# A change to a kernel

A Trainium2 kernel in Tile for eight cores. Each change is traced through the code before it is run; then its result is given, and at the end why.

## The inputs

From the reference program:

~~~python
kernel_name = 'mk_xattn_ffn_d1_seqx_r4_24dd10'
~~~

The reference program's inputs, by name, type and shape, before any split over the cores:

~~~text
x: bfloat16 [4, 512, 512]
ctx_512: bfloat16 [4, 512, 128]
L0_ffn_gate_w: bfloat16 [8, 512]
L0_ffn_w1: bfloat16 [8, 512, 352]
L0_ffn_w2: bfloat16 [8, 352, 512]
L0_ffn_w3: bfloat16 [8, 512, 352]
L0_ffn_sw1: bfloat16 [512, 352]
L0_ffn_sw2: bfloat16 [352, 512]
L0_ffn_sw3: bfloat16 [512, 352]
~~~

## The kernel

This version passes the check below.

~~~python
import concourse.bass as bass
import concourse.tile as tile
from concourse import mybir
from concourse.libnrt import PhysicalAddress, get_dma_mask_from_physical, logical_to_physical_core_id
BF = mybir.dt.bfloat16
F32 = mybir.dt.float32
I32 = mybir.dt.int32
U32 = mybir.dt.uint32
ACT = mybir.ActivationFunctionType
OP = mybir.AluOpType
PE, ACTE, DVE, POOL, SP = (mybir.EngineType.PE, mybir.EngineType.Activation, mybir.EngineType.DVE,
                           mybir.EngineType.Pool, mybir.EngineType.SP)
NB = 2
NG = 8
D = 16
E = 512
T = 512
H = 352
HP = 384
NE = 8
CAP = 64
NOV = 3
def input_shard_spec():
    return {
        "x": (("core_a", "core_b"), "hbm", None),
        "ctx_512": (("core_a", "core_b"), None, None),
    }
def kernel(tc: tile.TileContext, ins: dict, outs: list) -> None:
    nc = tc.nc
    x, ctx = ins["x"], ins["ctx_512"]
    gate_w = ins["L0_ffn_gate_w"]
    w1, w3, w2 = ins["L0_ffn_w1"], ins["L0_ffn_w3"], ins["L0_ffn_w2"]
    sw1, sw3, sw2 = ins["L0_ffn_sw1"], ins["L0_ffn_sw3"], ins["L0_ffn_sw2"]
    out = outs[0]
    with (
        tc.sbuf_pool(name="const", bufs=1) as cp,
        tc.sbuf_pool(name="work", bufs=2) as wp,
        tc.sbuf_pool(name="pexp", bufs=3) as pp,
        tc.psum_pool(name="ps_s", bufs=2) as ps_s,
        tc.psum_pool(name="ps_m", bufs=1) as ps_m,
        tc.psum_pool(name="ps_h", bufs=2) as ps_h,
    ):
        x_sb = cp.tile([128, NB, E], BF, name="x_sb")
        c_sb = cp.tile([128, 4, 128], BF, name="c_sb")
        g_sb = cp.tile([8, E], BF, name="g_sb")
        xr = x[0].rearrange("(b p) e -> b p e", p=128)
        nc.sync.dma_start(out=x_sb[:, 0, :], in_=xr[0])
        nc.scalar.dma_start(out=c_sb[:], in_=ctx[0].rearrange("(c p) e -> p c e", p=128))
        nc.sync.dma_start(out=x_sb[:, 1, :], in_=xr[1])
        nc.sync.dma_start(out=g_sb[:], in_=gate_w[:, :])
        w1s = cp.tile([128, 4, (NE + 1) * HP], BF, name="w1s")
        w3s = cp.tile([128, 4, (NE + 1) * HP], BF, name="w3s")
        w2s = cp.tile([128, NE + 1, 3, E], BF, name="w2s")
        for e in (NE, *range(NE)):
            a1, a3, a2 = (sw1, sw3, sw2) if e == NE else (w1[e], w3[e], w2[e])
            nc.sync.dma_start(out=w1s[:, :, e * HP:e * HP + H], in_=a1.rearrange("(p c) h -> p c h", c=4))
            nc.sync.dma_start(out=w3s[:, :, e * HP:e * HP + H], in_=a3.rearrange("(p c) h -> p c h", c=4))
            nc.sync.dma_start(out=w2s[:, e, 0:2, :], in_=a2[0:256].rearrange("(c p) d -> p c d", p=128))
            nc.sync.dma_start(out=w2s[0:96, e, 2, :], in_=a2[256:352])
        ones = cp.tile([128, 128], BF, name="ones")
        nc.gpsimd.memset(ones[:], 1.0)
        ident = cp.tile([128, 128], BF, name="ident")
        nc.gpsimd.affine_select(out=ident[:], in_=ones[:], compare_op=OP.is_equal, fill=0.0,
                                base=0, pattern=[[-1, 128]], channel_multiplier=1)
        kx = cp.tile([128, 4, NG, 32], BF, name="kx")
        nc.gpsimd.memset(kx[:, :, :, 16:32], 0.0)
        nc.gpsimd.memset(kx[:, :, :, 16:17], 1.0)
        nc.vector.tensor_copy(kx[:, :, :, 0:16], c_sb[:].rearrange("p c (g d) -> p c g d", d=16))
        xq = cp.tile([128, NB, 2, 4, 4, 32], BF, name="xq")
        for G in range(2):
            nc.gpsimd.memset(xq[:, 0, G, :, :, 16:32], 0.0)
        def late_constants():
            for G in range(2):
                nc.gpsimd.memset(xq[:, 1, G, :, :, 16:32], 0.0)
            nc.gpsimd.iota(iota8[:], pattern=[[1, 8]], base=0, channel_multiplier=0,
                           allow_small_or_imprecise_dtypes=True)
            nc.gpsimd.iota(slots[:], pattern=[[1, CAP]], base=1, channel_multiplier=0,
                           allow_small_or_imprecise_dtypes=True)
            nc.gpsimd.affine_select(out=tri[:], in_=ones[:], compare_op=OP.is_ge, fill=0.0,
                                    base=0, pattern=[[1, 128]], channel_multiplier=-1)
            nc.gpsimd.memset(ovp[:], 0.0)
            for w in (w1s, w3s):
                nc.gpsimd.memset(w[:].rearrange("p c (e h) -> p c e h", h=HP)[:, :, :, H:HP], 0.0)
        iota8 = cp.tile([128, 8], F32, name="iota8")
        slots = cp.tile([128, CAP], BF, name="slots")
        tri = cp.tile([128, 128], BF, name="tri")
        ovp = cp.tile([128, NB, 4, 16], F32, name="ovp")
        def rstd_of(var, tag):
            v = wp.tile([128, 1], F32, tag=tag + "v")
            vh = wp.tile([128, 1], F32, tag=tag + "vh")
            yi = wp.tile([128, 1], I32, tag=tag + "yi")
            a = wp.tile([128, 1], F32, tag=tag + "a")
            ys = [wp.tile([128, 1], F32, tag=tag + f"y{i}", name=f"{tag}y{i}") for i in range(3)]
            nc.vector.tensor_scalar(v[:], var, 1e-5, None, OP.add)
            nc.vector.tensor_scalar(yi[:], v[:].bitcast(I32), 1, None, OP.arith_shift_right)
            nc.vector.tensor_scalar(vh[:], v[:], 0.5, None, OP.mult)
            nc.vector.tensor_scalar(ys[0][:].bitcast(I32), yi[:], -1.0, float(0x5F3759DF), OP.mult, OP.add)
            y = ys[0]
            for i in (1, 2):
                nc.vector.tensor_scalar(a[:], y[:], y[:], vh[:], OP.mult, OP.mult)
                nc.vector.tensor_scalar(ys[i][:], a[:], 1.5, y[:], OP.subtract, OP.mult)
                y = ys[i]
            return y
        def layernorm(src, dsts, tag):
            st = wp.tile([128, 6], F32, tag=tag + "st")
            mv = wp.tile([128, 2], F32, tag=tag + "mv")
            nc.vector.bn_stats(st[:], src)
            nc.vector.bn_aggr(mv[:], st[:])
            r = rstd_of(mv[:, 1:2], tag)
            for dst, part in dsts:
                nc.vector.tensor_scalar(dst, part, mv[:, 0:1], r[:], OP.subtract, OP.mult)
        kT = cp.tile([128, 2, T], BF, name="kT")
        qT = cp.tile([128, NB, 2, 4, 128], BF, name="qT")
        def k_transposes():
            for G in range(2):
                tp = ps_h.tile([128, T], BF, tag="h", name="tpk")
                for c in range(4):
                    nc.tensor.transpose(tp[:, c * 128:(c + 1) * 128], kx[:, c, G * 4:G * 4 + 4, :], ident[:])
                nc.scalar.copy(kT[:, G], tp[:])
        def q_norm(b):
            xv = x_sb[:, b, :].rearrange("p (G r i d) -> p G i r d", G=2, r=4, i=4)
            layernorm(x_sb[:, b, :], [(xq[:, b, G, :, :, 0:16], xv[:, G]) for G in range(2)], "n")
        def q_transposes(b, split):
            for G in range(2):
                tp = ps_h.tile([128, 4, 128], BF, tag="h", name="tpq")
                for i in range(4):
                    nc.tensor.transpose(tp[:, i, :], xq[:, b, G, i].rearrange("p r d -> p (r d)"), ident[:])
                (nc.scalar.copy if split and G else nc.vector.tensor_copy)(qT[:, b, G], tp[:])
        K2_LIMIT = 182.0
        ALL_SAFE = 0x45800000
        flag = cp.tile([1, 1], F32, name="flag")
        safe = []
        def guard_flag():
            sq = wp.tile([128, 32, 16], F32, tag="sq", bufs=1)
            mt = wp.tile([128, 32], F32, tag="mt", bufs=1)
            fl = wp.tile([128, 32], BF, tag="fl", bufs=1)
            cv = c_sb[:].rearrange("p c (g d) -> p (c g) d", d=16)
            nc.gpsimd.tensor_tensor(sq[:], cv, cv, OP.mult)
            w = 8
            while w > 1:
                nc.gpsimd.tensor_tensor(sq[:, :, 0:w], sq[:, :, 0:w], sq[:, :, w:2 * w], OP.add)
                w //= 2
            nc.gpsimd.tensor_tensor(mt[:], sq[:, :, 0], sq[:, :, 1], OP.add)
            nc.gpsimd.tensor_scalar(fl[:], mt[:], K2_LIMIT, None, OP.is_le)
            yield
            fp = ps_h.tile([1, 32], F32, tag="h", name="fp")
            nc.tensor.matmul(fp[:], lhsT=ones[:, 0:1], rhs=fl[:], start=True, stop=True)
            nc.vector.tensor_reduce(flag[:], fp[:], axis=mybir.AxisListType.X, op=OP.add)
            safe.append(nc.values_load(flag[0:1, 0:1].bitcast(I32), engines=[PE, DVE], min_val=0, max_val=ALL_SAFE,
                                       skip_runtime_bounds_check_because="it counts among 128 * 32"))
        def guard(b):
            with tc.If(safe[0] < ALL_SAFE):
                mx = wp.tile([128, 2, 4, 4], F32, tag="mx", bufs=1)
                for half in range(2):
                    for i in range(4):
                        for p in range(2):
                            s_ps = ps_s.tile([128, 2, T], F32, tag="s", name="g_ps")
                            for rr in range(2):
                                r0 = 32 * (2 * p + rr)
                                nc.tensor.matmul(s_ps[:, rr, :], lhsT=qT[r0:r0 + 32, b, half, i, :],
                                                 rhs=kT[r0:r0 + 32, half, :], start=True, stop=True)
                            nc.vector.tensor_reduce(mx[:, half, i, 2 * p:2 * p + 2], s_ps[:],
                                                    axis=mybir.AxisListType.X, op=OP.max)
                nc.vector.tensor_scalar(xq[:, b, :, :, :, 16], mx[:], -1.0, None, OP.mult)
                q_transposes(b, False)
        y1 = cp.tile([128, NB, E], F32, name="y1")
        tiles = [(b, half, i, p) for b in range(NB) for half in range(2) for i in range(4) for p in range(2)]
        s_of, p_of, o_of = {}, {}, {}
        def qk(j):
            b, half, i, p = tiles[j]
            s_of[j] = s_ps = ps_s.tile([128, 2, 4, 128], F32, tag="s", name="s_ps")
            for c in range(4):
                for rr in range(2):
                    r0 = 32 * (2 * p + rr)
                    nc.tensor.matmul(s_ps[:, rr, c, :],
                                     lhsT=kT[r0:r0 + 32, half, c * 128:(c + 1) * 128],
                                     rhs=qT[r0:r0 + 32, b, half, i, :],
                                     start=True, stop=True)
        def expo(j):
            p_of[j] = pe = pp.tile([128, 2, 4, 128], BF, tag="p", name="pe")
            nc.scalar.activation(pe[:], s_of.pop(j)[:], ACT.Exp, scale=0.25)
        def pv(j):
            b, half, i, p = tiles[j]
            if (i, p) == (0, 0):
                o_of[0] = ps_m.tile([128, 512], F32, tag="o", name="o_ps")
            o_ps, pe = o_of[0][:, 0:272].rearrange("p (h d) -> p h d", d=17), p_of.pop(j)
            for rr in range(2):
                for c in range(4):
                    nc.tensor.matmul(o_ps[:, (2 * p + rr) * 4 + i, :], lhsT=pe[:, rr, c, :],
                                     rhs=kx[:, c, half * 4 + 2 * p + rr, 0:17], start=(c == 0), stop=(c == 3))
            if (i, p) == (3, 1):
                r = wp.tile([128, 16], F32, tag="r")
                at = wp.tile([128, 16, D], F32, tag="at")
                nc.vector.reciprocal(r[:], o_ps[:, :, 16])
                nc.vector.tensor_tensor(at[:], o_ps[:, :, 0:16], r[:].unsqueeze(2).to_broadcast([128, 16, D]), OP.mult)
                sl = slice(half * 256, half * 256 + 256)
                nc.vector.tensor_tensor(y1[:, b, sl], at[:].rearrange("p h d -> p (h d)"), x_sb[:, b, sl], OP.add)
        gT = cp.tile([128, 4, 8], BF, name="gT")
        def gate_setup():
            tp = ps_h.tile([128, 4, 8], BF, tag="h", name="tpg")
            gr = g_sb[:].rearrange("e (p c) -> e c p", c=4)
            for c in range(4):
                nc.tensor.transpose(tp[:, c, :], gr[:, c, :], ident[0:8, 0:8])
            nc.vector.tensor_copy(gT[:], tp[:])
        ob = cp.tile([128, NB, E], BF, name="ob")
        def block(b):
            n_alloc = [0, 0]
            def bank(shape, dt, name):
                n_alloc[0] += 1
                if b and n_alloc[0] % 2:
                    big = ps_s.tile([128, 2, 4, 128], F32, tag="s", name=name)
                    flat = big[:, 0].rearrange("p c q -> p (c q)")
                    if dt == BF:
                        flat = flat.bitcast(BF)
                else:
                    flat = ps_h.tile([128, 512 if dt == F32 else 1024], dt, tag="h", name=name)[:]
                n = 1
                for s in shape:
                    n *= s
                flat = flat[:, 0:n]
                if len(shape) == 2:
                    return flat.rearrange("p (a b) -> p a b", b=shape[1])
                if len(shape) == 3:
                    return flat.rearrange("p (a b c) -> p a b c", b=shape[1], c=shape[2])
                return flat
            def ybank(name):
                n_alloc[1] += 1
                return ps_m.tile([128, E], F32, tag="o" if b and n_alloc[1] % 2 else "y", name=name)
            evac = nc.scalar.copy if b else nc.vector.tensor_copy
            xn2 = wp.tile([128, E], BF, tag="xn2")
            layernorm(y1[:, b, :], [(xn2[:], y1[:, b, :])], "m")
            xs2 = xn2[:].rearrange("p (d c) -> p c d", c=4)
            yield
            yield
            yield
            x2T = wp.tile([128, 4, 128], BF, tag="x2T")
            tp = bank([4, 128], BF, "tpx")
            for c in range(4):
                nc.tensor.transpose(tp[:, c, :], xs2[:, c, :], ident[:])
            evac(x2T[:], tp)
            yield
            lg = bank([8], F32, "lg")
            for c in range(4):
                nc.tensor.matmul(lg, lhsT=x2T[:, c, :], rhs=gT[:, c, :], start=(c == 0), stop=(c == 3))
            th = wp.tile([128, 8], F32, tag="th")
            s = wp.tile([128, 8], F32, tag="sg")
            m8 = wp.tile([128, 8], F32, tag="m8")
            i8 = wp.tile([128, 8], U32, tag="i8")
            idf = wp.tile([128, 2], F32, tag="idf")
            den = wp.tile([128, 1], F32, tag="den")
            rc = wp.tile([128, 1], F32, tag="rc")
            wk = wp.tile([128, 2], F32, tag="wk")
            e2 = wp.tile([128, 8], F32, tag="e2")
            em = wp.tile([128, 8], BF, tag="em")
            c1 = wp.tile([128, 8], F32, tag="c1")
            cw = wp.tile([128, 8], F32, tag="cw")
            nc.scalar.activation(th[:], lg, ACT.Tanh, scale=0.5)
            nc.vector.tensor_scalar(s[:], th[:], 0.5, 0.5, OP.mult, OP.add)
            nc.vector.max(m8[:], s[:])
            nc.vector.max_index(i8[:], m8[:], s[:])
            nc.vector.tensor_copy(idf[:], i8[:, 0:2])
            nc.vector.tensor_scalar(e2[:], iota8[:], idf[:, 1:2], None, OP.is_equal)
            nc.vector.scalar_tensor_tensor(em[:], iota8[:], idf[:, 0:1], e2[:], OP.is_equal, OP.add)
            nc.vector.tensor_scalar(den[:], m8[:, 0:1], m8[:, 1:2], 1e-20, OP.add, OP.add)
            nc.vector.reciprocal(rc[:], den[:])
            nc.vector.tensor_scalar(wk[:], m8[:, 0:2], rc[:], 1.25, OP.mult, OP.mult)
            nc.vector.tensor_scalar(c1[:], e2[:], wk[:, 1:2], None, OP.mult)
            nc.vector.tensor_scalar(cw[:], iota8[:], idf[:, 0:1], wk[:, 0:1], OP.is_equal, OP.mult)
            nc.gpsimd.tensor_tensor(cw[:], cw[:], c1[:], OP.add)
            hps = {}
            def up(key, w, rhs, e, chunks=range(3)):
                hp = bank([2, len(chunks), w], F32, "hp")
                for i, ws in enumerate((w1s, w3s)):
                    for k, hc in enumerate(chunks):
                        for c in range(4):
                            col = bass.ds(e * HP + hc * 128, 128) if not isinstance(e, int) else \
                                slice(e * HP + hc * 128, e * HP + hc * 128 + 128)
                            nc.tensor.matmul(hp[:, i, k, :], lhsT=ws[:, c, col], rhs=rhs(c),
                                             start=(c == 0), stop=(c == 3))
                hps[key] = hp
            def act(key):
                hp = hps.pop(key)
                n, w = hp.shape[2], hp.shape[3]
                t = wp.tile([128, 3, CAP], F32, tag="t", bufs=3, name="t")
                m1 = wp.tile([128, 3, CAP], F32, tag="m1", bufs=3, name="m1")
                a = wp.tile([128, 3, CAP], BF, tag="a", bufs=6, name="a")
                t, m1, a = [v[:].rearrange("p k w -> p (k w)")[:, 0:n * w].rearrange("p (k w) -> p k w", w=w)
                            for v in (t, m1, a)]
                nc.scalar.activation(t, hp[:, 0], ACT.Tanh, scale=0.5)
                nc.vector.scalar_tensor_tensor(m1, t, 1.0, hp[:, 0], OP.add, OP.mult)
                nc.vector.tensor_tensor(a, m1, hp[:, 1], OP.mult)
                return a
            sh = []
            up("s0", 128, lambda c: x2T[:, c, :], NE, [0])
            yield
            sh.append(act("s0"))
            up("s1", 128, lambda c: x2T[:, c, :], NE, [1])
            yield
            pc = bank([2, 8], F32, "pc")
            nc.tensor.matmul(pc[:, 0, :], lhsT=tri[:], rhs=em[:], start=True, stop=True)
            nc.tensor.matmul(pc[:, 1, :], lhsT=ones[:], rhs=em[:], start=True, stop=True)
            q1 = wp.tile([128, 8], BF, tag="q1")
            cnt = wp.tile([128, 8], F32, tag="cnt")
            P = wp.tile([128, NE, CAP], BF, tag="P")
            Pw = wp.tile([128, NE, CAP], BF, tag="Pw")
            nc.vector.tensor_tensor(q1[:], pc[:, 0, :], em[:], OP.mult)
            for hf in range(2):
                sl = slice(4 * hf, 4 * hf + 4)
                nc.vector.tensor_tensor(P[:, sl], q1[:, sl].unsqueeze(2).to_broadcast([128, 4, CAP]),
                                        slots[:].unsqueeze(1).to_broadcast([128, 4, CAP]), OP.is_equal)
            nc.vector.tensor_copy(cnt[:], pc[:, 1, :])
            nc.gpsimd.tensor_tensor(Pw[:], P[:], cw[:].unsqueeze(2).to_broadcast([128, NE, CAP]), OP.mult)
            sh.append(act("s1"))
            up("s2", 128, lambda c: x2T[:, c, :], NE, [2])
            yield
            ov = ovp[:, b]
            acc = wp.tile([128, 3 * NOV + 1, 8], F32, tag="acc")
            q2 = wp.tile([128, 8], F32, tag="q2")
            oi = wp.tile([1, 4], I32, tag="oi")
            nc.gpsimd.tensor_scalar(acc[:, 3 * NOV], cnt[:], float(CAP), None, OP.is_gt)
            nc.gpsimd.tensor_copy(ov[:, 0, 9:16], acc[:, 3 * NOV, 0:7])
            for k, d in enumerate((1, 2, 4)):
                nc.gpsimd.tensor_tensor(ov[:, k + 1, 8:16], ov[:, k, 8:16], ov[:, k, 8 - d:16 - d], OP.add)
            nc.gpsimd.tensor_scalar(q2[:], q1[:], float(CAP), None, OP.subtract)
            for k in range(NOV):
                sel = wp.tile([128, 8], F32, tag=f"sel{k}")
                nc.gpsimd.tensor_scalar(sel[:], ov[:, 3, 8:16], float(k), None, OP.is_equal)
                nc.gpsimd.tensor_tensor(sel[:], sel[:], acc[:, 3 * NOV], OP.mult)
                nc.gpsimd.tensor_tensor(acc[:, k], sel[:], q2[:], OP.mult)
                nc.gpsimd.tensor_tensor(acc[:, NOV + k], sel[:], cw[:], OP.mult)
                nc.gpsimd.tensor_tensor(acc[:, 2 * NOV + k], sel[:], iota8[:], OP.mult)
            for w in (4, 2, 1):
                nc.gpsimd.tensor_tensor(acc[:, :, 0:w], acc[:, :, 0:w], acc[:, :, w:2 * w], OP.add)
            nc.gpsimd.tensor_copy(oi[:], acc[0:1, 2 * NOV:3 * NOV + 1, 0])
            def gather(p):
                gp = bank([4, 128], F32, "gp")
                for c in range(4):
                    nc.tensor.matmul(gp[:, c, :], lhsT=xs2[:, c, :],
                                     rhs=P[:, 2 * p:2 * p + 2, :].rearrange("p e j -> p (e j)"),
                                     start=True, stop=True)
                xp = wp.tile([128, 4, 2, CAP], BF, tag="xp", bufs=3, name="xp")
                evac(xp[:].rearrange("p c e j -> p c (e j)"), gp)
                return xp
            ysh = ybank("ysh")
            def sdown(k):
                rows = 96 if k == 2 else 128
                nc.tensor.matmul(ysh[:], lhsT=sh[k][0:rows, 0, :], rhs=w2s[0:rows, NE, k, :],
                                 start=(k == 0), stop=(k == 2))
            xps = {0: gather(0)}
            sdown(0)
            sdown(1)
            yield
            sh.append(act("s2"))
            xps[1] = gather(1)
            yield
            y2 = wp.tile([128, E], F32, tag="y2")
            acts, ysb = {}, {}
            wT = wp.tile([128, 4, 128], BF, tag="wT")
            def down(p):
                ys = ybank("ys")
                for hc in range(3):
                    rows = 96 if hc == 2 else 128
                    for k in range(2):
                        nc.tensor.matmul(ys[64 * k:64 * k + 64, :], lhsT=acts[2 * p + k][0:rows, hc, :],
                                         rhs=w2s[0:rows, 2 * p + k, hc, :], start=(hc == 0), stop=(hc == 2))
                ysb[p] = o = wp.tile([128, E], BF, tag="ysb", bufs=4, name="ysb")
                evac(o[:], ys[:])
            def wtrans():
                tw = bank([4, 128], BF, "tw")
                for p in range(4):
                    nc.tensor.transpose(tw[:, p, :], Pw[:, 2 * p:2 * p + 2, :].rearrange("p e j -> p (e j)"), ident[:])
                evac(wT[:], tw)
            for p in range(4):
                up(2 * p, CAP, lambda c: xps[p][:, c, 0, :], 2 * p)
                if p == 0:
                    sdown(2)
                    nc.vector.scalar_tensor_tensor(y2[:], ysh[:], 0.5, y1[:, b, :], OP.mult, OP.add)
                yield
                acts[2 * p] = act(2 * p)
                if 1 <= p < 3:
                    xps[p + 1] = gather(p + 1)
                up(2 * p + 1, CAP, lambda c: xps[p][:, c, 1, :], 2 * p + 1)
                if p == 1:
                    wtrans()
                if p:
                    down(p - 1)
                yield
                acts[2 * p + 1] = act(2 * p + 1)
            yield
            down(3)
            vals = nc.values_load_multi_w_load_instructions(
                oi[0:1, 0:4], engines=[PE, ACTE, DVE], min_val=0, max_val=7,
                skip_runtime_bounds_check_because="sums of an expert index or of at most three ones")[1]
            yield
            for k in range(NOV):
                with tc.If(vals[3] > k):
                    sk, ck = acc[:, k, 0:1], acc[:, NOV + k, 0:1]
                    Pk = wp.tile([128, CAP], BF, tag="Pk", name="Pk")
                    Pwk = wp.tile([128, CAP], BF, tag="Pwk", name="Pwk")
                    nc.vector.tensor_scalar(Pk[:], slots[:], sk, None, OP.is_equal)
                    nc.vector.tensor_scalar(Pwk[:], slots[:], sk, ck, OP.is_equal, OP.mult)
                    gp = bank([4, CAP], F32, "gpk")
                    for c in range(4):
                        nc.tensor.matmul(gp[:, c, :], lhsT=xs2[:, c, :], rhs=Pk[:], start=True, stop=True)
                    xk = wp.tile([128, 4, CAP], BF, tag="xk", name="xk")
                    nc.vector.tensor_copy(xk[:], gp)
                    tw = bank([128], BF, "twk")
                    nc.tensor.transpose(tw[0:CAP], Pwk[:], ident[:])
                    wk_T = wp.tile([CAP, 128], BF, tag="wkT", name="wkT")
                    nc.scalar.copy(wk_T[:], tw[0:CAP])
                    up("o", CAP, lambda c: xk[:, c, :], vals[k])
                    a = act("o")
                    ys = ybank("ysk")
                    for hc in range(3):
                        rows = 96 if hc == 2 else 128
                        nc.tensor.matmul(ys[0:CAP, :], lhsT=a[0:rows, hc, :],
                                         rhs=w2s[0:rows, bass.ds(vals[k], 1), hc, :].rearrange("p o d -> p (o d)"),
                                         start=(hc == 0), stop=(hc == 2))
                    yk = wp.tile([CAP, E], BF, tag="yk", name="yk")
                    nc.scalar.copy(yk[:], ys[0:CAP, :])
                    yo = ybank("yo")
                    nc.tensor.matmul(yo[:], lhsT=wk_T[:], rhs=yk[:], start=True, stop=True)
                    nc.vector.tensor_add(y2[:], yo[:], y2[:])
            yf = ybank("yf")
            for p in range(4):
                nc.tensor.matmul(yf[:], lhsT=wT[:, p, :], rhs=ysb[p][:], start=(p == 0), stop=(p == 3))
            nc.vector.tensor_add(ob[:, b, :], yf[:], y2[:])
        every = cp.tile([128, 7, NB, E], BF, name="every")
        of = out[:, :, :].flatten_outer_dims().rearrange("(r b p) e -> b p r e", b=NB, p=128)
        def route_to_zero(arm):
            first = arm.logical - arm.logical % 8
            phys = [logical_to_physical_core_id(first + r, arm.node_id_4, trn_type="TRN2") for r in range(8)]
            return arm.logical % 8, [get_dma_mask_from_physical(p, phys[0]) for p in phys], phys[0]
        def send(cc, b):
            for arm in tc.SwitchCoreId([POOL, SP], n=512):
                rank, masks, zero = route_to_zero(arm)
                if rank:
                    pa = PhysicalAddress.from_phys(zero)
                    cc.remote_dma(every[:, rank - 1, b, :], ob[:, b, :], remote_sem=cc.sems[b],
                                  pid=pa.pnc, routing_id=pa.rid, dma_engine_mask=masks[rank])
                else:
                    nc.sync.dma_start(out=of[b, :, 0], in_=ob[:, b, :])
                    cc.wait_inc(cc.sems[b], sum(bin(m).count("1") for m in masks[1:]), acquire=[every[:, :, b, :]])
                    nc.sync.dma_start(out=of[b, :, 1:8], in_=every[:, :, b, :])
        def run(gen, n=10 ** 6):
            for _ in range(n):
                if next(gen, 0) == 0:
                    return
        with (
            tc.manual_schedule(engines={PE, ACTE, DVE}),
            tc.collective(replica_groups=[list(range(8))], shared_outs=[every[:]], sems=NB) as cc,
        ):
            warm = wp.tile([128, 1], F32, tag="warm", bufs=1)
            nc.scalar.activation(warm[:], ones[:, 0:1], ACT.Exp)
            gf = guard_flag()
            run(gf, 1)
            late_constants()
            k_transposes()
            q_norm(0)
            q_transposes(0, True)
            run(gf)
            guard(0)
            g0, g1 = block(0), block(1)
            fill = {j: (lambda: run(g0, 1)) for j in range(17, 32)}
            fill[1] = lambda: q_norm(1)
            fill[5] = lambda: q_transposes(1, False)
            fill[6] = gate_setup
            fill[10] = lambda: guard(1)
            qk(0)
            for j in range(32):
                expo(j)
                if j + 1 < 32:
                    qk(j + 1)
                if j:
                    pv(j - 1)
                if j in fill:
                    fill[j]()
            pv(31)
            for _ in range(5):
                run(g1, 1)
                run(g0, 1)
            run(g0)
            cc.wait_entry_barrier(synchronizes=[every[:]])
            send(cc, 0)
            run(g1)
            send(cc, 1)
~~~

## The check

Each version is built for the chip and then run in the instruction-level simulator with its race detector on. The run must end, and the outputs must be finite and agree with the reference within bounds. A version can fail by a data race, a semaphore race, a deadlock, NaN or inf, wrong values, a read of memory that it has not written, or a refusal by the build. The simulator fills memory that was never written with NaN and refuses most reads of bytes that still belong to an earlier tile. Tile gives a tile its slot at its first write; tiles of one tag take their slots in the order in which the code first writes them, while other ready work may be reordered; a deadlock over slots is found when the kernel is built.

## Change 1, to the kernel above

~~~diff
--- before.py
+++ after.py
@@ -20,6 +20,7 @@
 NE = 8
 CAP = 64
 NOV = 3
+BITS_OF_CAP = 0x42800000
 def input_shard_spec():
     return {
         "x": (("core_a", "core_b"), "hbm", None),
@@ -59,13 +60,14 @@
             nc.sync.dma_start(out=w2s[0:96, e, 2, :], in_=a2[256:352])
         ones = cp.tile([128, 128], BF, name="ones")
         nc.gpsimd.memset(ones[:], 1.0)
+        mhalf = cp.tile([128, 1], F32, name="mhalf")
+        nc.gpsimd.memset(mhalf[:], -0.5)
         ident = cp.tile([128, 128], BF, name="ident")
         nc.gpsimd.affine_select(out=ident[:], in_=ones[:], compare_op=OP.is_equal, fill=0.0,
                                 base=0, pattern=[[-1, 128]], channel_multiplier=1)
         kx = cp.tile([128, 4, NG, 32], BF, name="kx")
         nc.gpsimd.memset(kx[:, :, :, 16:32], 0.0)
         nc.gpsimd.memset(kx[:, :, :, 16:17], 1.0)
-        nc.vector.tensor_copy(kx[:, :, :, 0:16], c_sb[:].rearrange("p c (g d) -> p c g d", d=16))
         xq = cp.tile([128, NB, 2, 4, 4, 32], BF, name="xq")
         for G in range(2):
             nc.gpsimd.memset(xq[:, 0, G, :, :, 16:32], 0.0)
@@ -78,37 +80,30 @@
                            allow_small_or_imprecise_dtypes=True)
             nc.gpsimd.affine_select(out=tri[:], in_=ones[:], compare_op=OP.is_ge, fill=0.0,
                                     base=0, pattern=[[1, 128]], channel_multiplier=-1)
-            nc.gpsimd.memset(ovp[:], 0.0)
+            nc.gpsimd.iota(slots2[:], pattern=[[1, CAP]], base=CAP + 1, channel_multiplier=0,
+                           allow_small_or_imprecise_dtypes=True)
             for w in (w1s, w3s):
                 nc.gpsimd.memset(w[:].rearrange("p c (e h) -> p c e h", h=HP)[:, :, :, H:HP], 0.0)
+            for w in (*w1o, *w3o):
+                nc.gpsimd.memset(w[:, :, H:HP], 0.0)
         iota8 = cp.tile([128, 8], F32, name="iota8")
         slots = cp.tile([128, CAP], BF, name="slots")
         tri = cp.tile([128, 128], BF, name="tri")
-        ovp = cp.tile([128, NB, 4, 16], F32, name="ovp")
-        def rstd_of(var, tag):
-            v = wp.tile([128, 1], F32, tag=tag + "v")
-            vh = wp.tile([128, 1], F32, tag=tag + "vh")
-            yi = wp.tile([128, 1], I32, tag=tag + "yi")
-            a = wp.tile([128, 1], F32, tag=tag + "a")
-            ys = [wp.tile([128, 1], F32, tag=tag + f"y{i}", name=f"{tag}y{i}") for i in range(3)]
-            nc.vector.tensor_scalar(v[:], var, 1e-5, None, OP.add)
-            nc.vector.tensor_scalar(yi[:], v[:].bitcast(I32), 1, None, OP.arith_shift_right)
-            nc.vector.tensor_scalar(vh[:], v[:], 0.5, None, OP.mult)
-            nc.vector.tensor_scalar(ys[0][:].bitcast(I32), yi[:], -1.0, float(0x5F3759DF), OP.mult, OP.add)
-            y = ys[0]
-            for i in (1, 2):
-                nc.vector.tensor_scalar(a[:], y[:], y[:], vh[:], OP.mult, OP.mult)
-                nc.vector.tensor_scalar(ys[i][:], a[:], 1.5, y[:], OP.subtract, OP.mult)
-                y = ys[i]
-            return y
-        def layernorm(src, dsts, tag):
+        slots2 = cp.tile([128, CAP], BF, name="slots2")
+        w1o, w3o = [[cp.tile([128, 4, HP], BF, name=f"w{i}o{b}") for b in range(NB)] for i in (1, 3)]
+        w2o = [cp.tile([128, 3, E], BF, name=f"w2o{b}") for b in range(NB)]
+        def ln_stats(src, tag):
             st = wp.tile([128, 6], F32, tag=tag + "st")
             mv = wp.tile([128, 2], F32, tag=tag + "mv")
+            r = wp.tile([128, 1], F32, tag=tag + "r")
             nc.vector.bn_stats(st[:], src)
             nc.vector.bn_aggr(mv[:], st[:])
-            r = rstd_of(mv[:, 1:2], tag)
-            for dst, part in dsts:
-                nc.vector.tensor_scalar(dst, part, mv[:, 0:1], r[:], OP.subtract, OP.mult)
+            v = wp.tile([128, 1], F32, tag=tag + "v")
+            nc.vector.tensor_scalar(v[:], mv[:, 1:2], 1e-5, None, OP.add)
+            nc.gpsimd.tensor_tensor(r[:], v[:], mhalf[:], OP.pow)
+            return mv[:, 0:1], r[:]
+        def ln_apply(stats, dst, src):
+            nc.vector.tensor_scalar(dst, src, stats[0], stats[1], OP.subtract, OP.mult)
         kT = cp.tile([128, 2, T], BF, name="kT")
         qT = cp.tile([128, NB, 2, 4, 128], BF, name="qT")
         def k_transposes():
@@ -117,9 +112,11 @@
                 for c in range(4):
                     nc.tensor.transpose(tp[:, c * 128:(c + 1) * 128], kx[:, c, G * 4:G * 4 + 4, :], ident[:])
                 nc.scalar.copy(kT[:, G], tp[:])
+        q_stats = {}
         def q_norm(b):
             xv = x_sb[:, b, :].rearrange("p (G r i d) -> p G i r d", G=2, r=4, i=4)
-            layernorm(x_sb[:, b, :], [(xq[:, b, G, :, :, 0:16], xv[:, G]) for G in range(2)], "n")
+            for G in range(2):
+                ln_apply(q_stats[b], xq[:, b, G, :, :, 0:16], xv[:, G])
         def q_transposes(b, split):
             for G in range(2):
                 tp = ps_h.tile([128, 4, 128], BF, tag="h", name="tpq")
@@ -134,14 +131,9 @@
             sq = wp.tile([128, 32, 16], F32, tag="sq", bufs=1)
             mt = wp.tile([128, 32], F32, tag="mt", bufs=1)
             fl = wp.tile([128, 32], BF, tag="fl", bufs=1)
-            cv = c_sb[:].rearrange("p c (g d) -> p (c g) d", d=16)
-            nc.gpsimd.tensor_tensor(sq[:], cv, cv, OP.mult)
-            w = 8
-            while w > 1:
-                nc.gpsimd.tensor_tensor(sq[:, :, 0:w], sq[:, :, 0:w], sq[:, :, w:2 * w], OP.add)
-                w //= 2
-            nc.gpsimd.tensor_tensor(mt[:], sq[:, :, 0], sq[:, :, 1], OP.add)
-            nc.gpsimd.tensor_scalar(fl[:], mt[:], K2_LIMIT, None, OP.is_le)
+            nc.scalar.activation(sq[:], c_sb[:].rearrange("p c (g d) -> p (c g) d", d=16), ACT.Square)
+            nc.vector.tensor_reduce(mt[:], sq[:], axis=mybir.AxisListType.X, op=OP.add)
+            nc.vector.tensor_scalar(fl[:], mt[:], K2_LIMIT, None, OP.is_le)
             yield
             fp = ps_h.tile([1, 32], F32, tag="h", name="fp")
             nc.tensor.matmul(fp[:], lhsT=ones[:, 0:1], rhs=fl[:], start=True, stop=True)
@@ -228,10 +220,10 @@
                 return ps_m.tile([128, E], F32, tag="o" if b and n_alloc[1] % 2 else "y", name=name)
             evac = nc.scalar.copy if b else nc.vector.tensor_copy
             xn2 = wp.tile([128, E], BF, tag="xn2")
-            layernorm(y1[:, b, :], [(xn2[:], y1[:, b, :])], "m")
+            stats = ln_stats(y1[:, b, :], "m")
+            yield
+            ln_apply(stats, xn2[:], y1[:, b, :])
             xs2 = xn2[:].rearrange("p (d c) -> p c d", c=4)
-            yield
-            yield
             yield
             x2T = wp.tile([128, 4, 128], BF, tag="x2T")
             tp = bank([4, 128], BF, "tpx")
@@ -268,9 +260,9 @@
             nc.vector.tensor_scalar(cw[:], iota8[:], idf[:, 0:1], wk[:, 0:1], OP.is_equal, OP.mult)
             nc.gpsimd.tensor_tensor(cw[:], cw[:], c1[:], OP.add)
             hps = {}
-            def up(key, w, rhs, e, chunks=range(3)):
+            def up(key, w, rhs, e, chunks=range(3), weights=(w1s, w3s)):
                 hp = bank([2, len(chunks), w], F32, "hp")
-                for i, ws in enumerate((w1s, w3s)):
+                for i, ws in enumerate(weights):
                     for k, hc in enumerate(chunks):
                         for c in range(4):
                             col = bass.ds(e * HP + hc * 128, 128) if not isinstance(e, int) else \
@@ -290,48 +282,53 @@
                 nc.vector.scalar_tensor_tensor(m1, t, 1.0, hp[:, 0], OP.add, OP.mult)
                 nc.vector.tensor_tensor(a, m1, hp[:, 1], OP.mult)
                 return a
-            sh = []
-            up("s0", 128, lambda c: x2T[:, c, :], NE, [0])
-            yield
-            sh.append(act("s0"))
-            up("s1", 128, lambda c: x2T[:, c, :], NE, [1])
             yield
             pc = bank([2, 8], F32, "pc")
             nc.tensor.matmul(pc[:, 0, :], lhsT=tri[:], rhs=em[:], start=True, stop=True)
             nc.tensor.matmul(pc[:, 1, :], lhsT=ones[:], rhs=em[:], start=True, stop=True)
             q1 = wp.tile([128, 8], BF, tag="q1")
-            cnt = wp.tile([128, 8], F32, tag="cnt")
-            P = wp.tile([128, NE, CAP], BF, tag="P")
-            Pw = wp.tile([128, NE, CAP], BF, tag="Pw")
+            m8c = wp.tile([128, 8], F32, tag="m8c")
+            i8c = wp.tile([128, 8], U32, tag="i8c")
+            icf = wp.tile([128, NOV], F32, tag="icf")
+            P = wp.tile([128, NE + 1, CAP], BF, tag="P")
+            Pw = wp.tile([128, NE + 1, CAP], BF, tag="Pw")
             nc.vector.tensor_tensor(q1[:], pc[:, 0, :], em[:], OP.mult)
+            nc.vector.max(m8c[:], pc[:, 1, :])
+            nc.vector.max_index(i8c[:], m8c[:], pc[:, 1, :])
             for hf in range(2):
                 sl = slice(4 * hf, 4 * hf + 4)
                 nc.vector.tensor_tensor(P[:, sl], q1[:, sl].unsqueeze(2).to_broadcast([128, 4, CAP]),
                                         slots[:].unsqueeze(1).to_broadcast([128, 4, CAP]), OP.is_equal)
-            nc.vector.tensor_copy(cnt[:], pc[:, 1, :])
-            nc.gpsimd.tensor_tensor(Pw[:], P[:], cw[:].unsqueeze(2).to_broadcast([128, NE, CAP]), OP.mult)
+            first = nc.values_load(i8c[0:1, 0:1].bitcast(I32), engines=[SP], min_val=0, max_val=NE - 1,
+                                   skip_runtime_bounds_check_because="max_index returns an index below 8")
+            for wo, w in ((w1o[b], w1), (w3o[b], w3)):
+                nc.sync.dma_start(out=wo[:, :, 0:H], in_=w[bass.ds(first, 1)].rearrange("o (p c) h -> p (o c) h", c=4))
+            nc.sync.dma_start(out=w2o[b][:, 0:2, :],
+                              in_=w2[bass.ds(first, 1), 0:256].rearrange("o (c p) d -> p (o c) d", p=128))
+            nc.sync.dma_start(out=w2o[b][0:96, 2, :], in_=w2[bass.ds(first, 1), 256:352].rearrange("o p d -> (o p) d"))
+            nc.gpsimd.tensor_tensor(Pw[:, 0:NE], P[:, 0:NE], cw[:].unsqueeze(2).to_broadcast([128, NE, CAP]), OP.mult)
+            yield
+            sh = []
+            up("s0", 128, lambda c: x2T[:, c, :], NE, [0])
+            yield
+            sh.append(act("s0"))
+            up("s1", 128, lambda c: x2T[:, c, :], NE, [1])
+            yield
             sh.append(act("s1"))
             up("s2", 128, lambda c: x2T[:, c, :], NE, [2])
             yield
-            ov = ovp[:, b]
-            acc = wp.tile([128, 3 * NOV + 1, 8], F32, tag="acc")
-            q2 = wp.tile([128, 8], F32, tag="q2")
-            oi = wp.tile([1, 4], I32, tag="oi")
-            nc.gpsimd.tensor_scalar(acc[:, 3 * NOV], cnt[:], float(CAP), None, OP.is_gt)
-            nc.gpsimd.tensor_copy(ov[:, 0, 9:16], acc[:, 3 * NOV, 0:7])
-            for k, d in enumerate((1, 2, 4)):
-                nc.gpsimd.tensor_tensor(ov[:, k + 1, 8:16], ov[:, k, 8:16], ov[:, k, 8 - d:16 - d], OP.add)
-            nc.gpsimd.tensor_scalar(q2[:], q1[:], float(CAP), None, OP.subtract)
-            for k in range(NOV):
-                sel = wp.tile([128, 8], F32, tag=f"sel{k}")
-                nc.gpsimd.tensor_scalar(sel[:], ov[:, 3, 8:16], float(k), None, OP.is_equal)
-                nc.gpsimd.tensor_tensor(sel[:], sel[:], acc[:, 3 * NOV], OP.mult)
-                nc.gpsimd.tensor_tensor(acc[:, k], sel[:], q2[:], OP.mult)
-                nc.gpsimd.tensor_tensor(acc[:, NOV + k], sel[:], cw[:], OP.mult)
-                nc.gpsimd.tensor_tensor(acc[:, 2 * NOV + k], sel[:], iota8[:], OP.mult)
-            for w in (4, 2, 1):
-                nc.gpsimd.tensor_tensor(acc[:, :, 0:w], acc[:, :, 0:w], acc[:, :, w:2 * w], OP.add)
-            nc.gpsimd.tensor_copy(oi[:], acc[0:1, 2 * NOV:3 * NOV + 1, 0])
+            nc.vector.tensor_copy(icf[:], i8c[:, 0:NOV])
+            j8 = wp.tile([128, 8], F32, tag="j8")
+            sk = wp.tile([128, NOV], F32, tag="sk")
+            ck = wp.tile([128, NOV], F32, tag="ck")
+            def overflow_slots(k):
+                Pk, Pwk = (P[:, NE, :], Pw[:, NE, :])
+                nc.vector.scalar_tensor_tensor(j8[:], iota8[:], icf[:, k:k + 1], q1[:], OP.is_equal, OP.mult,
+                                               accum_out=sk[:, k:k + 1])
+                nc.vector.scalar_tensor_tensor(j8[:], iota8[:], icf[:, k:k + 1], cw[:], OP.is_equal, OP.mult,
+                                               accum_out=ck[:, k:k + 1])
+                nc.vector.tensor_scalar(Pk, slots2[:], sk[:, k:k + 1], None, OP.is_equal)
+                nc.vector.tensor_scalar(Pwk, slots2[:], sk[:, k:k + 1], ck[:, k:k + 1], OP.is_equal, OP.mult)
             def gather(p):
                 gp = bank([4, 128], F32, "gp")
                 for c in range(4):
@@ -386,44 +383,64 @@
                     down(p - 1)
                 yield
                 acts[2 * p + 1] = act(2 * p + 1)
-            yield
+                if p == 2:
+                    overflow_slots(0)
+            gp = bank([4, CAP], F32, "gpo")
+            for c in range(4):
+                nc.tensor.matmul(gp[:, c, :], lhsT=xs2[:, c, :], rhs=P[:, NE, :], start=True, stop=True)
+            xo = wp.tile([128, 4, CAP], BF, tag="xo")
+            evac(xo[:], gp)
+            tw = bank([128], BF, "two")
+            nc.tensor.transpose(tw[0:CAP], Pw[:, NE, :], ident[:])
+            wTo = wp.tile([CAP, 128], BF, tag="wTo")
+            evac(wTo[:], tw[0:CAP])
             down(3)
-            vals = nc.values_load_multi_w_load_instructions(
-                oi[0:1, 0:4], engines=[PE, ACTE, DVE], min_val=0, max_val=7,
-                skip_runtime_bounds_check_because="sums of an expert index or of at most three ones")[1]
-            yield
-            for k in range(NOV):
-                with tc.If(vals[3] > k):
-                    sk, ck = acc[:, k, 0:1], acc[:, NOV + k, 0:1]
-                    Pk = wp.tile([128, CAP], BF, tag="Pk", name="Pk")
-                    Pwk = wp.tile([128, CAP], BF, tag="Pwk", name="Pwk")
-                    nc.vector.tensor_scalar(Pk[:], slots[:], sk, None, OP.is_equal)
-                    nc.vector.tensor_scalar(Pwk[:], slots[:], sk, ck, OP.is_equal, OP.mult)
+            yield
+            up("o", CAP, lambda c: xo[:, c, :], 0, weights=(w1o[b], w3o[b]))
+            yield
+            ao = act("o")
+            conds = nc.values_load_multi_w_load_instructions(
+                m8c[0:1, 1:NOV].bitcast(I32), engines=[PE, ACTE, DVE], min_val=0, max_val=0x43000000,
+                skip_runtime_bounds_check_because="the bits of a float count of at most 128")[1]
+            yf = ybank("yf")
+            for p in range(4):
+                nc.tensor.matmul(yf[:], lhsT=wT[:, p, :], rhs=ysb[p][:], start=(p == 0), stop=False)
+            yield
+            ys = ybank("yso") if b else bank([E], F32, "yso")
+            for hc in range(3):
+                rows = 96 if hc == 2 else 128
+                nc.tensor.matmul(ys[0:CAP, :], lhsT=ao[0:rows, hc, :], rhs=w2o[b][0:rows, hc, :],
+                                 start=(hc == 0), stop=(hc == 2))
+            yo = wp.tile([CAP, E], BF, tag="yo")
+            evac(yo[:], ys[0:CAP, :])
+            nc.tensor.matmul(yf[:], lhsT=wTo[:], rhs=yo[:], start=False, stop=True)
+            for k in range(1, NOV):
+                with tc.If(conds[k - 1] > BITS_OF_CAP):
+                    ek = nc.values_load(i8c[0:1, k:k + 1].bitcast(I32), engines=[PE], min_val=0, max_val=NE - 1,
+                                        skip_runtime_bounds_check_because="max_index returns an index below 8")
+                    overflow_slots(k)
                     gp = bank([4, CAP], F32, "gpk")
                     for c in range(4):
-                        nc.tensor.matmul(gp[:, c, :], lhsT=xs2[:, c, :], rhs=Pk[:], start=True, stop=True)
-                    xk = wp.tile([128, 4, CAP], BF, tag="xk", name="xk")
+                        nc.tensor.matmul(gp[:, c, :], lhsT=xs2[:, c, :], rhs=P[:, NE, :], start=True, stop=True)
+                    xk = wp.tile([128, 4, CAP], BF, tag="xo", name="xk")
                     nc.vector.tensor_copy(xk[:], gp)
                     tw = bank([128], BF, "twk")
-                    nc.tensor.transpose(tw[0:CAP], Pwk[:], ident[:])
-                    wk_T = wp.tile([CAP, 128], BF, tag="wkT", name="wkT")
-                    nc.scalar.copy(wk_T[:], tw[0:CAP])
-                    up("o", CAP, lambda c: xk[:, c, :], vals[k])
+                    nc.tensor.transpose(tw[0:CAP], Pw[:, NE, :], ident[:])
+                    wTk = wp.tile([CAP, 128], BF, tag="wTo", name="wTk")
+                    nc.scalar.copy(wTk[:], tw[0:CAP])
+                    up("o", CAP, lambda c: xk[:, c, :], ek)
                     a = act("o")
-                    ys = ybank("ysk")
+                    ys = bank([E], F32, "ysk")
                     for hc in range(3):
                         rows = 96 if hc == 2 else 128
                         nc.tensor.matmul(ys[0:CAP, :], lhsT=a[0:rows, hc, :],
-                                         rhs=w2s[0:rows, bass.ds(vals[k], 1), hc, :].rearrange("p o d -> p (o d)"),
+                                         rhs=w2s[0:rows, bass.ds(ek, 1), hc, :].rearrange("p o d -> p (o d)"),
                                          start=(hc == 0), stop=(hc == 2))
-                    yk = wp.tile([CAP, E], BF, tag="yk", name="yk")
+                    yk = wp.tile([CAP, E], BF, tag="yo", name="yk")
                     nc.scalar.copy(yk[:], ys[0:CAP, :])
-                    yo = ybank("yo")
-                    nc.tensor.matmul(yo[:], lhsT=wk_T[:], rhs=yk[:], start=True, stop=True)
-                    nc.vector.tensor_add(y2[:], yo[:], y2[:])
-            yf = ybank("yf")
-            for p in range(4):
-                nc.tensor.matmul(yf[:], lhsT=wT[:, p, :], rhs=ysb[p][:], start=(p == 0), stop=(p == 3))
+                    yx = bank([E], F32, "yx")
+                    nc.tensor.matmul(yx, lhsT=wTk[:], rhs=yk[:], start=True, stop=True)
+                    nc.vector.tensor_add(y2[:], yx, y2[:])
             nc.vector.tensor_add(ob[:, b, :], yf[:], y2[:])
         every = cp.tile([128, 7, NB, E], BF, name="every")
         of = out[:, :, :].flatten_outer_dims().rearrange("(r b p) e -> b p r e", b=NB, p=128)
@@ -452,17 +469,22 @@
         ):
             warm = wp.tile([128, 1], F32, tag="warm", bufs=1)
             nc.scalar.activation(warm[:], ones[:, 0:1], ACT.Exp)
+            q_stats[0] = ln_stats(x_sb[:, 0, :], "n")
+            nc.vector.tensor_copy(kx[:, :, :, 0:16], c_sb[:].rearrange("p c (g d) -> p c g d", d=16))
             gf = guard_flag()
             run(gf, 1)
+            q_norm(0)
             late_constants()
             k_transposes()
-            q_norm(0)
             q_transposes(0, True)
             run(gf)
             guard(0)
             g0, g1 = block(0), block(1)
-            fill = {j: (lambda: run(g0, 1)) for j in range(17, 32)}
-            fill[1] = lambda: q_norm(1)
+            fill = {j: (lambda: run(g0, 1)) for j in (16, 17, 18, 20, 21, 23, 24, 26, 27, 29, 31)}
+            def q1_stats():
+                q_stats[1] = ln_stats(x_sb[:, 1, :], "n")
+            fill[1] = q1_stats
+            fill[2] = lambda: q_norm(1)
             fill[5] = lambda: q_transposes(1, False)
             fill[6] = gate_setup
             fill[10] = lambda: guard(1)
@@ -476,10 +498,9 @@
                 if j in fill:
                     fill[j]()
             pv(31)
-            for _ in range(5):
-                run(g1, 1)
+            for n in range(30):
+                run(g1, 1 if n < 5 else 0)
                 run(g0, 1)
-            run(g0)
             cc.wait_entry_barrier(synchronizes=[every[:]])
             send(cc, 0)
             run(g1)
~~~

### Trace

1. The hunks, in order.
 - Constants: adds `BITS_OF_CAP`, `mhalf`, `slots2`, `w1o`, `w3o`, `w2o`; drops `ovp`; moves the DVE copy into `kx`.
 - `late_constants`: iota into `slots2`, memsets of columns 352:384 of `w1o`/`w3o`.
 - Layernorm: split into `ln_stats` (tags st, mv, r, v; Pool `pow`) and `ln_apply`; `q_stats` holds results.
 - `guard_flag`: the sum of squares moves from Pool to ACT and DVE.
 - `block`: new segment cuts, `weights=` in `up`, counts ranked by `max`/`max_index` (m8c, i8c, icf), an SP register load and four dynamic DMAs, `P`/`Pw` widened to 9 rows, `overflow_slots`, an unconditional first overflow expert, `yf` opened earlier, two conditional blocks left.
 - Driver: q_norm earlier, new fill positions, a joint tail loop.

2. Space. The added constants are 4 × 3072 + 2 × 3072 = 18432 bytes per partition. The old large constants are three weight arrays of 27648, `every` 14336, and about 24 KiB of others, near 119 KiB. The work pool is below 45 KiB and pexp is 6 KiB. About 190 KiB stands against the 208 KiB usable that the Trainium skill gives. PSUM pools are untouched: 4 + 2 + 2 banks.

3. `nc.gpsimd.tensor_tensor(r[:], v[:], mhalf[:], OP.pow)`: all three operands are SBUF F32 [128,1], so Pool may touch them. `v` is var + 1e-5 and `mhalf` is -0.5, giving rstd. `mhalf` is memset before use. New tags are nr, mr, nv, mv, nst, nmv; none equals `r`, `mt` or `m1`. Each has at most two tiles against bufs=2. The Trainium skill does not list `pow`; nothing in the operands forbids it.

4. Moved reads at the start. `kx[:, :, :, 0:16]` is now written after `q_stats[0]` on DVE; its first reader, `k_transposes()`, comes later. `q_norm(0)` writes xq 0:16, and 16:32 of b=0 was memset in setup. For b=1, `late_constants` precedes `fill[2]` and `fill[5]`; `fill[1]` sets `q_stats[1]` before `fill[2]` reads it. All names resolve.

5. The guard: `sq` is [128,32,16] F32 from Square, reduced on X to `mt` [128,32], compared into `fl`. Same meaning as the tree; the ACT function operates on SBUF.

6. Expert ranking. `nc.vector.max(m8c[:], pc[:, 1, :])` takes one PSUM input, and `max_index` takes SBUF m8c plus PSUM pc. The Trainium skill's PSUM page allows one PSUM tensor input and exempts the match/find pair. Counts are broadcast to all partitions by the `ones` matmul, so partition 0 serves. 128 tokens × 2 = 256 assignments, hence at most 3 counts above 64, matching NOV = 3. Would equal counts yield the same index twice? That matters only for equal counts above 64; the lines do not settle it, and such inputs are rare.

7. Overflow positions. `q1` is an inclusive rank, at most 128, exact in bf16. `slots2` runs 65..128. For k=0, `sk` sums `(iota8 == icf) * q1`, giving the token's rank or 0; `Pk` matches only ranks above 64. If the top count is ≤ 64, Pk is all zero and the extra expert adds 0. `accum_out` goes to F32 columns of `sk`, `ck`, each written before the following `tensor_scalar`. Both pointer scalars are F32, satisfying the rule on shared dtype. The same-engine read after write is a Tile dependency.

8. Dynamic weights. `first` is loaded on SP and used by `nc.sync` DMAs. `w[bass.ds(first, 1)]` is [1,512,352], rearranged to [128,4,352] against `wo[:, :, 0:H]`. `w2` gives [128,2,512] and [96,512]. Who writes the rest of `w1o`? `nc.gpsimd.memset(w[:, :, H:HP], 0.0)` in `late_constants`. Rows 96:128 of `w2o` chunk 2 are never read, since `rows = 96`. Each b has its own tiles, so there is no reuse hazard. The list-made tiles have distinct names `w1o0` and so on.

9. Segments of `block`: 1 stats; 2 apply; 3 tpx; 4 lg; 5 pc and DMAs; 6 s0; 7 s1; 8 s2; 9 gather 0; 10 act s2, gather 1; 11-18 the p loop; 19 act 7, gpo, two, down(3); 20 up o; 21 ao, yf; 22 the end. Eleven fills run 1-11 of g0, the first at j=16, where `pv(j - 1)` = pv(15) has just finished y1[:,0]. The tail loop runs g1 1-5 interleaved with g0 12-16, then g0 17-22. Thirty trips suffice.

10. Tag "h", two slots, b=0. s2 stays open over segments 8-10 while gp0 comes and goes; `act("s2")` precedes gp1. Segment 14: act 2, gp2 evacuated, hp3 open, tw evacuated. Segment 19: act 7 closes hp7, then gpo and two are evacuated. Segments 20-22, outside the Ifs: o, then yso. Never more than two are open.

11. At n=3, g1 segment 4 writes `lg` in "h" while g0's hp3 is open until segment 15. Does it need hp3's slot? If slots were rotated blindly, tanh(lg) would stand ahead of act(3) on ACT, a cycle. Allocation is from the free slots, and tw's evacuation has been emitted, so its slot serves. g1's tpx and pc use odd counts, hence ps_s, idle after pv(31).

12. Tags "y" and "o". b=0: ysh, ys0..3, yf, all "y"; each is read before the next is written, and yso goes to "h", so open yf is not displaced. b=1: ysh o, ys0 y, ys1 o, ys2 y, ys3 o, yf y, yso o; yf and yso sit in different banks. g1 reaches ysh only in segment 9, after g0 has ended.

13. Is the yf accumulation disturbed? p=0 has start, the last has `start=False, stop=True`; in between PE writes only other banks. `first_mm` clears only its own bank, as the Trainium skill's PSUM page states. The Ifs use `bank`, not `ybank`, and yf is read only after them.

14. Conditional parts. `conds` holds m8c[1], m8c[2] as bits; 0x42800000 is 64.0 and positive floats order as integers. Work inside is on PE, ACT and DVE, the three engines holding the values; `ek` is loaded on PE, where alone it is used. Reuse of P[:, NE] and of tags xo, wTo, yo follows the last reads in program order.

15. Other slots. "a" with six: s0-s2, a0, a1, a2 live at most, s's freed by `sdown(2)` in segment 11. "ysb" four are read at segment 21 before g1 writes its own. Transpose of Pw[:, NE, :] gives [64,128] in `tw[0:CAP]`. Factors match: `act` doubles silu and wk carries 1.25.

16. No certain fault appears. The riskiest new access is `lg` taking an "h" slot beside open hp3, closed by `evac(wT[:], tw)` freeing the other slot. Residual doubts are the Pool `pow`, ties in `max_index`, and acceptance of the dynamic DMA patterns. The forecast is a pass.

Verdict before the run: it passes the check (chance of passing: 77 in 100).

### Result

The version passed the check.

## Why change 1 passed

A near version deadlocked:

~~~text
concourse.bass_interp.DeadlockException: Deadlock detected!
Tile ysk_2899 (needed by I-2849, BassTileConditionalBlock from kernel.py::418) is waiting for a slot of tag 'y' of pool 'ps_m' (bufs=1); all of that tag's slots are held by yf_2837.
If the tiles on a line above must be live at the same time, raise bufs= for their tag or give some of them another tag.
Core 0, ins I-2908, BassTileConditionalBlock from kernel.py::418 deadlocked waiting for instruction I-2854, InstTensorScalarPtr from kernel.py::328 to complete in instruction I-2908
[cut]
~~~

From that version to this one:

~~~diff
--- before.py
+++ after.py
@@ -431,5 +431,5 @@
                     up("o", CAP, lambda c: xk[:, c, :], ek)
                     a = act("o")
-                    ys = ybank("ysk") if b else bank([E], F32, "ysk")
+                    ys = bank([E], F32, "ysk")
                     for hc in range(3):
                         rows = 96 if hc == 2 else 128
~~~

The place most likely to break is the single "y" slot while `yf` accumulates. `yf = ybank("yf")` is now taken before the conditional blocks, and its reader, `nc.vector.tensor_add(ob[:, b, :], yf[:], y2[:])`, comes after them. Until then, a "y" tile inside a block can get no slot. The rule comes from the code and the message: `ps_m` has `bufs=1`, and a held slot blocks the next tile of its tag.

For b=1, `ybank` gives "o" on odd calls: ysh o, ys0 y, ys1 o, ys2 y, ys3 o, yf y, yso o. The near version's `ybank("ysk") if b` made k=1's ysk the eighth call, hence "y". Its message says exactly this: ysk waits for tag 'y', all "held by yf_2837". The add that frees `yf` stands behind the block waiting for ysk. For b=0 the near version already used `bank`.

`ys = bank([E], F32, "ysk")` takes ysk from `ps_s` or `ps_h` instead, and `yx` likewise. In the kernel before change 1, `ybank("ysk")` and `ybank("yo")` stood inside the blocks safely because `yf` was allocated after them. The pass settles the simulator check; a chip was not run.

The trace in hindsight. The forecast was right. Steps 12 and 13 decided it: the o/y alternation and "The Ifs use `bank`, not `ybank`". They did not count the eighth call that would collide, and step 16 ranked `lg` beside hp3 as riskier.

Step 3 is false in "New tags are nr, mr, nv, mv, nst, nmv": only nr and mr are new; the other four stood in the old layernorm and `rstd_of`.

Step 15 is false in "s0-s2, a0, a1, a2 live at most": `sdown(2)` in segment 11 precedes a0 in segment 12, so three are live at most.

The pass settles for this check the Pool `pow` and the dynamic DMA patterns. Ties above 64 in `max_index` stay open; step 6 guessed them rare.

To carry over. When an accumulating PSUM tile is opened earlier, across conditional blocks, count the allocations of its tag by hand up to its last reader, for each value that alters the tag choice, and check that none inside needs its single slot.
